# Two-layer compressed interaction network with pooled features and a dense tower

A Trainium2 kernel in raw Bass, and a series of changes to it. Each change is traced through the code, then its result is given.

The batch is worked in chunks of 512 columns, 128 batch rows by four embedding dimensions, with eight chunks to a block of rows. For each block GpSimd gathers embeddings, the scalar engine regroups them, the tensor engine transposes them into `turn_ps`, which is `prev_ps[:, 1, :]`, and the result goes through `xt_stage` to the DRAM scratch `xt`, from which the sync engine loads replicated copies. The vector engine multiplies pairs into `prod`, the scalar engine rounds them into `hi`, the vector engine forms `lo`, and the tensor engine accumulates three passes into `acc0` or `acc1`; GpSimd makes the remaining layer-1 products in `whole` and the pooled sums. A dense tower follows the last chunk. Every order between engines, and, apart from the tensor engine's accumulating matmuls, between instructions of one engine that share a buffer, comes from hand-placed semaphore counts such as `product_ready`, `xt_staged` and `prev_in_psum`.

## The inputs

The reference program's inputs, by name, type and shape:

~~~text
dense_ctx: float32 [512, 16]
ids: int32 [512, 32]
tbl_0: float32 [1250, 32]
tbl_1: float32 [12500, 32]
tbl_2: float32 [1250, 32]
tbl_3: float32 [1000, 32]
tbl_4: float32 [125000, 32]
tbl_5: float32 [1000, 32]
tbl_6: float32 [12500, 32]
tbl_7: float32 [1250, 32]
tbl_8: float32 [12500, 32]
tbl_9: float32 [12500, 32]
tbl_10: float32 [1000, 32]
tbl_11: float32 [1250, 32]
tbl_12: float32 [125000, 32]
tbl_13: float32 [12500, 32]
tbl_14: float32 [125000, 32]
tbl_15: float32 [1000, 32]
tbl_16: float32 [125000, 32]
tbl_17: float32 [1250, 32]
tbl_18: float32 [12500, 32]
tbl_19: float32 [125000, 32]
tbl_20: float32 [125000, 32]
tbl_21: float32 [12500, 32]
tbl_22: float32 [1000, 32]
tbl_23: float32 [1250, 32]
tbl_24: float32 [125000, 32]
tbl_25: float32 [1250, 32]
tbl_26: float32 [1250, 32]
tbl_27: float32 [1250, 32]
tbl_28: float32 [1250, 32]
tbl_29: float32 [1000, 32]
tbl_30: float32 [1000, 32]
tbl_31: float32 [1000, 32]
W_top1: float32 [272, 512]
b_top1: float32 [512]
W_top2: float32 [512, 256]
b_top2: float32 [256]
W_top3: float32 [256, 1]
L0_rec_filter_0: float32 [1, 1024, 128]
L0_rec_filter_1: float32 [1, 4096, 128]
~~~

## The kernel

This version passes the check below.

~~~python
from contextlib import ExitStack
import concourse.bass as bass
from concourse import mybir
ALU = mybir.AluOpType
ACT = mybir.ActivationFunctionType
F32 = mybir.dt.float32
F32R = mybir.dt.float32r
I32 = mybir.dt.int32
P = 128
N_IN_FLIGHT = 4
def cin_tower(nc, dense_ctx, ids, tables, W_top1, b_top1, W_top2, b_top2, W_top3,
              filter_0, filter_1, eye, fold_scale, out):
    B, D_CTX = dense_ctx.shape
    F = ids.shape[1]
    D = tables[0].shape[1]
    N = filter_0.shape[2]
    H1 = W_top1.shape[1]
    H2 = W_top2.shape[1]
    BT = B // P
    DC = 4
    C = DC * P
    CPB = D // DC
    CHUNKS = BT * CPB
    ROWS = F + 16
    KT = 4
    J = N // 32
    G = F // 4
    GS = G // 2
    L1_PAIRS = J * GS // 2
    L0_PAIRS = KT // 2
    PAIRS = L1_PAIRS + L0_PAIRS
    R = N_IN_FLIGHT
    assert (F, D, N, B % P) == (32, 32, 128, 0)
    assert (2 * PAIRS) % R == 0 and (2 * L0_PAIRS) % R == 0 and L1_PAIRS % R == 0
    xt = nc.dram_tensor("xt_scratch", (CHUNKS, ROWS, C), F32).ap()
    w0_mm = nc.dram_tensor("w0_second_index_twice", (F, 2 * F, N), F32).ap()
    w0_hh = nc.dram_tensor("w0_first_index_twice", (2 * F, F, N), F32).ap()
    CH = ROWS * C
    with ExitStack() as ctx:
        def sb(name, shape, dt=F32):
            return ctx.enter_context(nc.sbuf_tensor(name, shape, dt))
        def psum(name, shape):
            return ctx.enter_context(nc.psum_tensor(name, shape, F32))
        def sem(name):
            return ctx.enter_context(nc.semaphore(name))
        acc0 = psum("acc0", [P, C])
        acc1 = psum("acc1", [P, C])
        prev_ps = psum("prev_ps", [P, 2, C])
        turn_ps = prev_ps[:, 1, :]
        prod = psum("prod", [P, 2, 2, C])
        identity = sb("identity", [P, P])
        halves = sb("halves", [P, 1])
        idx = sb("idx", [P, F], I32)
        emb = sb("emb", [P, F * D])
        emb_sorted = sb("emb_sorted", [P, CPB, F * DC])
        xt_stage = sb("xt_stage", [P, CPB, P])
        xa = sb("xa", [P, 2, G, C])
        xb = sb("xb", [P, KT, C])
        xm = sb("xm", [P, C])
        x16 = sb("x16", [16, 2, C])
        prev = sb("prev", [P, 2, C])
        prev_rep = sb("prev_rep", [P, 2, J, C])
        relu1 = sb("relu1", [P, 2, C])
        hi = sb("hi", [P, R, 2, C], F32R)
        lo = sb("lo", [P, R, 2, C], F32R)
        whole = sb("whole", [P, R, 2, C])
        small = sb("small", [16, C])
        small_hi = sb("small_hi", [16, C], F32R)
        small_lo = sb("small_lo", [16, C], F32R)
        w1_raw = sb("w1_raw", [P, J, GS, N])
        w1_hi = sb("w1_hi", [P, J, GS, N], F32R)
        w1_lo = sb("w1_lo", [P, J, GS, N], F32R)
        w1_whole = sb("w1_whole", [P, J, G - GS, N])
        w0_a = sb("w0_a", [P, KT, N])
        w0_b = sb("w0_b", [P, KT, N])
        w0_hi = sb("w0_hi", [P, KT, N], F32R)
        w0_lo = sb("w0_lo", [P, KT, N], F32R)
        w16_a = sb("w16_a", [16, N])
        w16_b = sb("w16_b", [16, N])
        w16_hi = sb("w16_hi", [16, N], F32R)
        w16_lo = sb("w16_lo", [16, N], F32R)
        sum0 = sb("sum0", [P, C])
        sum1 = sb("sum1", [P, C])
        half_sum = sb("half_sum", [P, 2, 2 * P])
        pooled0 = sb("pooled0", [P, BT, P])
        pooled1 = sb("pooled1", [P, BT + 1, P])
        ctx_in = sb("ctx_in", [P, BT, D_CTX])
        ctx_t = sb("ctx_t", [D_CTX, B])
        wt1_sb = sb("wt1_sb", [P, 2, H1])
        wt1_ctx = sb("wt1_ctx", [D_CTX, H1])
        wt2_sb = sb("wt2_sb", [P, H1 // P, H2])
        wt3_sb = sb("wt3_sb", [P, H2 // P])
        bt1_sb = sb("bt1_sb", [P, H1 // P])
        bt2_sb = sb("bt2_sb", [P, H2 // P])
        h1 = xa[:, 0, 0:H1 // P, :]
        h2 = xa[:, 1, 0:H2 // P, :]
        y = small[0:1, :]
        ids_loaded = sem("ids_loaded")
        consts_loaded = sem("consts_loaded")
        w0_doubled = sem("w0_doubled")
        w0_loaded = sem("w0_loaded")
        w1_loaded = sem("w1_loaded")
        tower_loaded = sem("tower_loaded")
        w0_folded = sem("w0_folded")
        w_hi_ready = sem("w_hi_ready")
        w_lo_ready = sem("w_lo_ready")
        gathered = sem("gathered")
        sorted_d = sem("sorted_d")
        transposed = sem("transposed")
        xt_staged = sem("xt_staged")
        xt_written = sem("xt_written")
        l0_loaded = sem("l0_loaded")
        xa_loaded = [sem(f"xa_loaded_{q}") for q in range(2)]
        prev_replicated = [sem(f"prev_replicated_{q}") for q in range(2)]
        prev_in_psum = sem("prev_in_psum")
        product_ready = sem("product_ready")
        hi_ready = sem("hi_ready")
        lo_ready = sem("lo_ready")
        split_used = sem("split_used")
        small_ready = sem("small_ready")
        small_hi_ready = sem("small_hi_ready")
        small_lo_ready = sem("small_lo_ready")
        whole_ready = sem("whole_ready")
        whole_free = sem("whole_free")
        l0_done = sem("l0_done")
        l0_evacuated = sem("l0_evacuated")
        l1_cleared = sem("l1_cleared")
        l1_evacuated = sem("l1_evacuated")
        summed0 = sem("summed0")
        summed1 = sem("summed1")
        folded0 = sem("folded0")
        folded1 = sem("folded1")
        ctx_turned = sem("ctx_turned")
        ctx_ready = sem("ctx_ready")
        tower_mm = sem("tower_mm")
        tower_relu = sem("tower_relu")
        y_ready = sem("y_ready")
        y_written = sem("y_written")
        def split_base(c):
            return 2 * L0_PAIRS + PAIRS * c
        LAST_BASE = split_base(CHUNKS - 2) + L1_PAIRS
        def loop_chunks(eng, body, prep, begin=None):
            with eng.Fori(0, BT - 1) as bt:
                if begin:
                    begin(bt + 1)
                with eng.Fori(0, CPB // 2 - 1) as pair:
                    body(bt * (CPB // 2) + pair)
                prep(bt + 1)
                body(bt * (CPB // 2) + (CPB // 2 - 1))
            with eng.Fori((BT - 1) * (CPB // 2), CHUNKS // 2 - 1) as half:
                body(half)
        def dram(tensor, offset, dims):
            return bass.AP(tensor.tensor, offset, dims)
        block = ctx.enter_context(nc.Block())
        @block.sync
        def _(sp):
            sp.dma_start(idx[:], ids[0:P, :]).then_inc(ids_loaded, 16)
            sp.dma_start(identity[:], eye).then_inc(consts_loaded, 16)
            sp.dma_start(halves[:], fold_scale).then_inc(consts_loaded, 16)
            sp.dma_start(ctx_in[:], dense_ctx.rearrange("(t p) f -> p t f", p=P)).then_inc(consts_loaded, 16)
            for j in range(J):
                for g in range(G):
                    dst = w1_raw[:, j, g, :] if g < GS else w1_whole[:, j, g - GS, :]
                    src = dram(filter_1, (g * N + 32 * j) * N, [[N, 32], [G * N * N, 4], [1, N]])
                    sp.dma_start(dst, src).then_inc(w1_loaded, 16)
            def work_out(x):
                return sp.snap(sp.to_reg(x))
            def load_ids(bt):
                at = bt * (P * F) if isinstance(bt, int) else work_out(bt * (P * F))
                sp.dma_start(idx[:], dram(ids, at, [[F, P], [1, F]])).then_inc(ids_loaded, 16)
            def write_xt(bt):
                value = int if isinstance(bt, int) else work_out
                first = bt * (CPB * CH)
                staged, written = value(2 * bt + 2), value(32 * bt + 32)
                sp.wait_ge(xt_staged, staged)
                sp.dma_start(dram(xt, first, [[P, P], [CH, CPB], [1, P]]), xt_stage[:]).then_inc(xt_written, 16)
                sp.dma_start(dram(xt, first + F * C, [[P, 64], [CH, CPB], [1, P]]),
                             xt_stage[0:64]).then_inc(xt_written, 16)
                sp.wait_ge(xt_written, written)
            def load_l0(at):
                sp.dma_start(xb[:], dram(xt, at, [[C, F], [KT * C, 4], [1, KT * C]])).then_inc(l0_loaded, 16)
                sp.dma_start(xm[:], dram(xt, at, [[C, F], [0, 4], [1, C]])).then_inc(l0_loaded, 16)
                sp.dma_start(x16[:], dram(xt, at, [[C, 16], [16 * C, 2], [1, C]])).then_inc(l0_loaded, 16)
            def load_xa(at, q):
                sp.dma_start(xa[:, q], dram(xt, at, [[0, 32], [G * C, 4], [1, G * C]])).then_inc(
                    xa_loaded[q], 16)
            def replicate_prev(q):
                for j in range(J):
                    part = prev[32 * j:32 * (j + 1), q, :]
                    src = bass.AP(part.tensor, part.offset, [list(part.ap[0]), [0, 4], [1, C]])
                    sp.dma_start(prev_rep[:, q, j, :], src).then_inc(prev_replicated[q], 16)
            write_xt(0)
            load_l0(0)
            load_xa(0, 0)
            sp.wait_ge(small_ready, 1)
            load_l0(CH)
            load_xa(CH, 1)
            sp.wait_ge(l0_evacuated, 1)
            replicate_prev(0)
            def two_chunks(it, last=False):
                value = int if last else work_out
                for par in range(2):
                    c = 2 * it + par
                    next_but_one = (c + 2) * CH
                    c_plus_2, prev_copies = value(c + 2), value(J * c)
                    wholes, wholes_after = value(L1_PAIRS * c), value(L1_PAIRS * (c + 1))
                    products_after = value(split_base(c) + L1_PAIRS)
                    if not last:
                        sp.wait_ge(small_ready, c_plus_2)
                        load_l0(next_but_one)
                    if not (last and par):
                        sp.wait_ge(l0_evacuated, c_plus_2)
                        sp.wait_ge(prev_in_psum, prev_copies)
                        sp.wait_ge(whole_ready, wholes)
                        replicate_prev(1 - par)
                    if not last:
                        sp.wait_ge(product_ready, products_after)
                        sp.wait_ge(whole_ready, wholes_after)
                        load_xa(next_but_one, par)
            loop_chunks(sp, two_chunks, write_xt, load_ids)
            two_chunks(CHUNKS // 2 - 1, last=True)
            sp.wait_ge(y_ready, 1)
            sp.dma_start(out.rearrange("b o -> o b"), y).then_inc(y_written, 16)
            sp.wait_ge(y_written, 16)
        @block.gpsimd
        def _(pool):
            def gather(fields):
                for f in fields:
                    pool.indirect_dma_start(
                        emb[:, D * f:D * (f + 1)], None, tables[f],
                        bass.IndirectOffsetOnAxis(ap=idx[:, f:f + 1], axis=0)).then_inc(gathered, 16)
            pool.wait_ge(ids_loaded, 16)
            gather(range(F))
            pool.memset(sum1[:], 0.0).then_inc(summed1, 1)
            def fold(which, total, summed, count, folded, before, dst):
                pool.wait_ge(summed, count)
                pool.tensor_tensor(half_sum[:, which, :], total[:, 0:2 * P], total[:, 2 * P:C],
                                   ALU.add).then_inc(folded, 1)
                pool.wait_ge(folded, before + 1)
                pool.tensor_tensor(dst, half_sum[:, which, 0:P], half_sum[:, which, P:2 * P],
                                   ALU.add).then_inc(folded, 1)
            def chunk(bt, dg, gathers):
                c = bt * CPB + dg
                par = dg % 2
                for k in range(L1_PAIRS):
                    j, g = k // (GS // 2), GS + 2 * (k % (GS // 2))
                    if k == 0:
                        pool.wait_ge(xa_loaded[par], 16 * (bt * (CPB // 2) + dg // 2 + 1))
                        pool.wait_ge(prev_replicated[par], 16 * J * (bt * (CPB // 2) + dg // 2 + 1))
                    pool.wait_ge(whole_free, L1_PAIRS * c + k + 1)
                    pool.tensor_tensor(
                        whole[:, k % R], xa[:, par, g:g + 2, :],
                        prev_rep[:, par, j, None, :].to_broadcast([P, 2, C]), ALU.mult).then_inc(whole_ready, 1)
                    if gathers:
                        gather(gathers[k * len(gathers) // L1_PAIRS:(k + 1) * len(gathers) // L1_PAIRS])
                    if k == 2 and dg != 1:
                        pool.wait_ge(l1_evacuated, c + 1)
                        if dg == 2:
                            pool.wait_ge(folded1, 2 * bt + 2)
                            pool.tensor_tensor(sum1[:], relu1[:, 0, :], relu1[:, 1, :], ALU.add).then_inc(summed1, 2)
                        else:
                            pool.wait_ge(summed1, c + 1)
                            pool.tensor_tensor(sum1[:], sum1[:], relu1[:, par, :], ALU.add).then_inc(summed1, 1)
                        if dg == 0:
                            fold(1, sum1, summed1, c + 2, folded1, 2 * bt, pooled1[:, bt, :])
                    if k == 5 and dg != CPB - 1:
                        pool.wait_ge(l0_evacuated, c + 2)
                        if dg == 0:
                            pool.wait_ge(folded0, 2 * bt)
                            pool.tensor_tensor(sum0[:], prev[:, 0, :], prev[:, 1, :], ALU.add).then_inc(summed0, 2)
                        else:
                            pool.wait_ge(summed0, c + 1)
                            pool.tensor_tensor(sum0[:], sum0[:], prev[:, 1 - par, :], ALU.add).then_inc(summed0, 1)
                        if dg == CPB - 2:
                            fold(0, sum0, summed0, c + 2, folded0, 2 * bt, pooled0[:, bt, :])
            with pool.Fori(0, BT - 1) as bt:
                pool.wait_ge(ids_loaded, 16 * (bt + 2))
                pool.wait_ge(sorted_d, bt + 1)
                for dg in range(CPB):
                    lot = F // (CPB // 2)
                    chunk(bt, dg, range(lot * dg, lot * (dg + 1)) if dg < CPB // 2 else None)
            for dg in range(CPB):
                chunk(BT - 1, dg, None)
            pool.wait_ge(l1_evacuated, CHUNKS + 1)
            pool.wait_ge(summed1, CHUNKS + 1)
            pool.tensor_tensor(sum1[:], sum1[:], relu1[:, 0, :], ALU.add).then_inc(summed1, 1)
            fold(1, sum1, summed1, CHUNKS + 2, folded1, 2 * BT, pooled1[:, BT, :])
        @block.scalar
        def _(act):
            for r in range(2):
                act.dma_start(dram(w0_mm, r * F * N, [[2 * F * N, F], [1, F * N]]),
                              dram(filter_0, 0, [[F * N, F], [1, F * N]])).then_inc(w0_doubled, 16)
                act.dma_start(dram(w0_hh, r * F * F * N, [[F * N, F], [1, F * N]]),
                              dram(filter_0, 0, [[F * N, F], [1, F * N]])).then_inc(w0_doubled, 16)
            act.dma_start(w16_a[:], dram(filter_0, 16 * N, [[(F + 1) * N, 16], [1, N]])).then_inc(w0_loaded, 16)
            act.dma_start(w16_b[:], dram(filter_0, 16 * F * N, [[(F + 1) * N, 16], [1, N]])).then_inc(w0_loaded, 16)
            act.wait_ge(w0_doubled, 64)
            act.dma_start(w0_a[:], dram(w0_mm, 0, [[(2 * F + 1) * N, F], [KT * N, 4], [1, KT * N]])).then_inc(
                w0_loaded, 16)
            for t in range(KT):
                act.dma_start(w0_b[:, t, :], dram(w0_hh, t * F * N, [[(F + 1) * N, F], [KT * F * N, 4], [1, N]])
                              ).then_inc(w0_loaded, 16)
            act.dma_start(wt1_sb[:], W_top1[0:2 * P, :].rearrange("(t p) n -> p t n", p=P)).then_inc(tower_loaded, 16)
            act.dma_start(wt1_ctx[:], W_top1[2 * N:2 * N + D_CTX, :]).then_inc(tower_loaded, 16)
            act.dma_start(wt2_sb[:], W_top2.rearrange("(t p) n -> p t n", p=P)).then_inc(tower_loaded, 16)
            with nc.allow_non_contiguous_dma(reason="a few hundred words, once"):
                act.dma_start(wt3_sb[:], W_top3.rearrange("(t p) n -> p (t n)", p=P)).then_inc(tower_loaded, 16)
                act.dma_start(bt1_sb[:], b_top1.rearrange("(t p) -> p t", p=P)).then_inc(tower_loaded, 16)
                act.dma_start(bt2_sb[:], b_top2.rearrange("(t p) -> p t", p=P)).then_inc(tower_loaded, 16)
            act.wait_ge(w0_folded, 3)
            act.activation(w0_hi[:], w0_a[:], ACT.Copy).then_inc(w_hi_ready, 1)
            act.activation(w16_hi[:], w16_a[:], ACT.Copy).then_inc(w_hi_ready, 1)
            act.wait_ge(w1_loaded, 16 * J * G)
            act.activation(w1_hi[:], w1_raw[:], ACT.Copy).then_inc(w_hi_ready, 1)
            act.wait_ge(ctx_turned, 1)
            act.activation(ctx_t[:], acc0[0:D_CTX, :], ACT.Copy).then_inc(ctx_ready, 1)
            def stage_xt(bt):
                act.wait_ge(gathered, 16 * F * (bt + 1))
                act.wait_ge(transposed, 2 * bt)
                act.activation(emb_sorted[:].rearrange("b g (h d) -> b g h d", h=F),
                               emb[:].rearrange("b (h g d) -> b g h d", h=F, g=CPB),
                               ACT.Copy).then_inc(sorted_d, 1)
                for half in range(2):
                    act.wait_ge(transposed, 2 * bt + half + 1)
                    if half == 0:
                        act.wait_ge(xt_written, 32 * bt)
                    act.activation(xt_stage[:, 4 * half:4 * half + 4, :], turn_ps, ACT.Copy).then_inc(xt_staged, 1)
                act.wait_ge(xt_staged, 2 * bt + 2)
            def split_high(n, slot):
                act.wait_ge(product_ready, n + 1)
                act.activation(hi[:, slot % R], prod[:, slot % 2], ACT.Copy).then_inc(hi_ready, 1)
            def small_high(c):
                act.wait_ge(small_ready, c + 1)
                act.activation(small_hi[:], small[:], ACT.Copy).then_inc(small_hi_ready, 1)
            def relu_l0(c, q):
                act.wait_ge(l0_done, c + 1)
                act.activation(prev[:, q, :], acc0[:], ACT.Relu).then_inc(l0_evacuated, 1)
            stage_xt(0)
            for c in range(2):
                if c == 1:
                    act.wait_ge(small_lo_ready, 1)
                    act.wait_ge(l0_done, 1)
                for k in range(L0_PAIRS):
                    split_high(L0_PAIRS * c + k, L0_PAIRS * c + k)
                small_high(c)
                if c == 0:
                    relu_l0(0, 0)
            act.wait_ge(prev_replicated[0], 16 * J)
            act.activation(prev_ps[:, 0, :], prev_rep[:, 0, 0, :], ACT.Copy).then_inc(prev_in_psum, 1)
            def chunk(it, par, base, last):
                c = 2 * it + par
                b0 = PAIRS * par if not last else (PAIRS * 0 if par == 0 else L1_PAIRS)
                for k in range(L1_PAIRS):
                    if k % 2 == 0:
                        j = k // 2 + 1
                        if j < J:
                            act.wait_ge(product_ready, base + k if k else base - L0_PAIRS)
                            act.activation(prev_ps[:, j % 2, :], prev_rep[:, par, j, :], ACT.Copy).then_inc(
                                prev_in_psum, 1)
                        elif not (last and par):
                            act.wait_ge(product_ready, base + k)
                            act.wait_ge(prev_replicated[1 - par], 16 * J * (it + 1 + par))
                            act.activation(prev_ps[:, 0, :], prev_rep[:, 1 - par, 0, :], ACT.Copy).then_inc(
                                prev_in_psum, 1)
                    act.wait_ge(split_used, base + k - R + 1)
                    split_high(base + k, b0 + k)
                    if k == 1:
                        act.wait_ge(l1_cleared, 1)
                        act.wait_ge(whole_free, L1_PAIRS * c + R)
                        act.wait_ge(summed1, c)
                        act.activation(relu1[:, par, :], acc1[:], ACT.Relu).then_inc(l1_evacuated, 1)
                    if k == 3 and not (last and par):
                        act.wait_ge(prev_replicated[1 - par], 16 * J * (it + par))
                        act.wait_ge(summed0, c)
                        relu_l0(c + 1, 1 - par)
                if not last:
                    for k in range(L1_PAIRS, PAIRS):
                        act.wait_ge(split_used, base + k - R + 1)
                        split_high(base + k, b0 + k)
                    act.wait_ge(l0_done, c + 2)
                    small_high(c + 2)
            def two_chunks(it):
                for par in range(2):
                    chunk(it, par, split_base(2 * it + par), False)
            loop_chunks(act, two_chunks, stage_xt)
            chunk(CHUNKS // 2 - 1, 0, split_base(CHUNKS - 2), True)
            chunk(CHUNKS // 2 - 1, 1, LAST_BASE, True)
            act.wait_ge(whole_free, L1_PAIRS * CHUNKS + R)
            act.wait_ge(summed1, CHUNKS)
            act.activation(relu1[:, 0, :], acc1[:], ACT.Relu).then_inc(l1_evacuated, 1)
            act.wait_ge(tower_loaded, 16 * 6)
            for q in range(H1 // P):
                act.wait_ge(tower_mm, q + 1)
                act.activation(h1[:, q, :], prod[:, q // 2, q % 2, :], ACT.Relu,
                               bias=bt1_sb[:, q:q + 1]).then_inc(tower_relu, 1)
            for q in range(H2 // P):
                act.wait_ge(tower_mm, H1 // P + q + 1)
                act.activation(h2[:, q, :], prev_ps[:, q, :], ACT.Relu,
                               bias=bt2_sb[:, q:q + 1]).then_inc(tower_relu, 1)
            act.wait_ge(tower_mm, H1 // P + H2 // P + 1)
            act.activation(y, acc0[0:1, :], ACT.Copy).then_inc(y_ready, 1)
        @block.vector
        def _(dve):
            dve.memset(acc1[:], 0.0).then_inc(l1_cleared, 1)
            dve.wait_ge(consts_loaded, 48)
            dve.wait_ge(w0_loaded, 16 * (3 + KT))
            dve.tensor_tensor(w0_a[:], w0_a[:], w0_b[:], ALU.add).then_inc(w0_folded, 1)
            dve.tensor_tensor(w16_a[:], w16_a[:], w16_b[:], ALU.add).then_inc(w0_folded, 1)
            dve.wait_ge(w0_folded, 2)
            dve.tensor_scalar(w0_a[:, 0, :], w0_a[:, 0, :], halves[:, 0:1], None, ALU.mult).then_inc(w0_folded, 1)
            dve.wait_ge(w0_folded, 3)
            dve.wait_ge(w_hi_ready, 2)
            dve.tensor_tensor(w0_lo[:], w0_a[:], w0_hi[:].bitcast(F32), ALU.subtract).then_inc(w_lo_ready, 1)
            dve.tensor_tensor(w16_lo[:], w16_a[:], w16_hi[:].bitcast(F32), ALU.subtract).then_inc(w_lo_ready, 1)
            dve.wait_ge(w_hi_ready, 3)
            dve.tensor_tensor(w1_lo[:], w1_raw[:], w1_hi[:].bitcast(F32), ALU.subtract).then_inc(w_lo_ready, 1)
            def low(n, slot):
                dve.wait_ge(hi_ready, n + 1)
                dve.tensor_tensor(lo[:, slot % R], prod[:, slot % 2], hi[:, slot % R].bitcast(F32),
                                  ALU.subtract).then_inc(lo_ready, 1)
            def product_l0(t, slot):
                dve.tensor_tensor(prod[:, slot % 2], xb[:, 2 * t:2 * t + 2, :],
                                  xm[:, None, :].to_broadcast([P, 2, C]), ALU.mult).then_inc(product_ready, 1)
            def small_product():
                dve.tensor_tensor(small[:], x16[:, 0, :], x16[:, 1, :], ALU.mult).then_inc(small_ready, 1)
            def small_low(c):
                dve.wait_ge(small_hi_ready, c + 1)
                dve.tensor_tensor(small_lo[:], small[:], small_hi[:].bitcast(F32),
                                  ALU.subtract).then_inc(small_lo_ready, 1)
            for c in range(2):
                n = L0_PAIRS * c
                dve.wait_ge(l0_loaded, 48 * (c + 1))
                if c:
                    dve.wait_ge(lo_ready, n)
                    dve.wait_ge(small_lo_ready, 1)
                product_l0(0, n)
                product_l0(1, n + 1)
                if c:
                    dve.wait_ge(l0_done, 1)
                small_product()
                low(n, n)
                low(n + 1, n + 1)
                small_low(c)
            def chunk(it, par, base, last):
                c = 2 * it + par
                b0 = PAIRS * par if not last else (PAIRS * 0 if par == 0 else L1_PAIRS)
                pairs = L1_PAIRS if last else PAIRS
                dve.wait_ge(xa_loaded[par], 16 * (it + 1))
                for k in range(pairs):
                    dve.wait_ge(lo_ready, base + k - 1)
                    if k < L1_PAIRS:
                        j, g = k // 2, 2 * (k % 2)
                        if k % 2 == 0:
                            dve.wait_ge(prev_in_psum, J * c + j + 1)
                        dve.tensor_tensor(prod[:, (b0 + k) % 2], xa[:, par, g:g + 2, :],
                                          prev_ps[:, j % 2, None, :].to_broadcast([P, 2, C]),
                                          ALU.mult).then_inc(product_ready, 1)
                    else:
                        if k == L1_PAIRS:
                            dve.wait_ge(l0_loaded, 48 * (c + 3))
                        product_l0(k - L1_PAIRS, b0 + k)
                    if k:
                        dve.wait_ge(split_used, base + k - R)
                        low(base + k - 1, b0 + k - 1)
                if not last:
                    dve.wait_ge(small_lo_ready, c + 2)
                    small_product()
                dve.wait_ge(split_used, base + pairs - R)
                low(base + pairs - 1, b0 + pairs - 1)
                if not last:
                    dve.wait_ge(l0_done, c + 2)
                    small_low(c + 2)
            with dve.Fori(0, CHUNKS // 2 - 1) as it:
                for par in range(2):
                    chunk(it, par, split_base(2 * it + par), False)
            chunk(CHUNKS // 2 - 1, 0, split_base(CHUNKS - 2), True)
            chunk(CHUNKS // 2 - 1, 1, LAST_BASE, True)
        @block.tensor
        def _(pe):
            pe.sem_inc(whole_free, R)
            pe.wait_ge(consts_loaded, 48)
            for t in range(BT):
                turn = pe.transpose(acc0[0:D_CTX, P * t:P * (t + 1)], ctx_in[:, t, :], identity[:])
            turn.then_inc(ctx_turned, 1)
            pe.wait_ge(ctx_ready, 1)
            def transpose_x(bt):
                pe.wait_ge(sorted_d, bt + 1)
                for half in range(2):
                    if half == 1:
                        pe.wait_ge(xt_staged, 2 * bt + 1)
                    for q in range(4):
                        turn = pe.transpose(turn_ps[:, P * q:P * (q + 1)], emb_sorted[:, 4 * half + q, :], identity[:])
                    turn.then_inc(transposed, 1)
            def three_passes(acc, w_hi, w_lo, v_hi, v_lo, start, stop):
                pe.matmul(acc, w_hi, v_hi, start=start, stop=False)
                pe.matmul(acc, w_hi, v_lo, start=False, stop=False)
                return pe.matmul(acc, w_lo, v_hi, start=False, stop=stop)
            def layer0(c, n, slot):
                for t in range(KT):
                    if t % 2 == 0:
                        pe.wait_ge(lo_ready, n + t // 2 + 1)
                    s = (slot + t // 2) % R
                    mm = three_passes(acc0[:], w0_hi[:, t, :], w0_lo[:, t, :], hi[:, s, t % 2, :],
                                      lo[:, s, t % 2, :], t == 0, False)
                    if t % 2 == 1:
                        mm.then_inc(split_used, 1)
                pe.wait_ge(small_lo_ready, c + 1)
                three_passes(acc0[:], w16_hi[:], w16_lo[:], small_hi[:], small_lo[:], False, True).then_inc(
                    l0_done, 1)
            transpose_x(0)
            pe.wait_ge(w_lo_ready, 3)
            layer0(0, 0, 0)
            pe.wait_ge(l0_evacuated, 1)
            layer0(1, L0_PAIRS, L0_PAIRS)
            def chunk(it, par, base, last):
                c = 2 * it + par
                b0 = PAIRS * par if not last else (PAIRS * 0 if par == 0 else L1_PAIRS)
                pe.wait_ge(l1_evacuated, c + 1)
                for k in range(L1_PAIRS):
                    j, g = k // 2, 2 * (k % 2)
                    s = (b0 + k) % R
                    pe.wait_ge(lo_ready, base + k + 1)
                    for u in range(2):
                        mm = three_passes(acc1[:], w1_hi[:, j, g + u, :], w1_lo[:, j, g + u, :],
                                          hi[:, s, u, :], lo[:, s, u, :], k == 0 and u == 0, False)
                    mm.then_inc(split_used, 1)
                    pe.wait_ge(whole_ready, L1_PAIRS * c + k + 1)
                    for u in range(2):
                        mm = pe.matmul(acc1[:], w1_whole[:, j, g + u, :], whole[:, k % R, u, :],
                                       start=False, stop=k == L1_PAIRS - 1 and u == 1)
                    mm.then_inc(whole_free, 1)
                if not last:
                    pe.wait_ge(l0_evacuated, c + 2)
                    layer0(c + 2, base + L1_PAIRS, b0 + L1_PAIRS)
            def two_chunks(it):
                for par in range(2):
                    chunk(it, par, split_base(2 * it + par), False)
            def prep(bt):
                pe.wait_ge(product_ready, split_base(bt * CPB) + (L1_PAIRS - 3 * PAIRS))
                transpose_x(bt)
            loop_chunks(pe, two_chunks, prep)
            chunk(CHUNKS // 2 - 1, 0, split_base(CHUNKS - 2), True)
            chunk(CHUNKS // 2 - 1, 1, LAST_BASE, True)
            pe.wait_ge(tower_loaded, 16 * 6)
            pe.wait_ge(folded1, 2 * BT + 2)
            for q in range(H1 // P):
                cols = slice(P * q, P * (q + 1))
                a = prod[:, q // 2, q % 2, :]
                pe.matmul(a, wt1_sb[:, 0, cols], pooled0[:], start=True, stop=False)
                pe.matmul(a, wt1_ctx[:, cols], ctx_t[:], start=False, stop=False)
                pe.matmul(a, wt1_sb[:, 1, cols], pooled1[:, 1:BT + 1, :], start=False, stop=True).then_inc(tower_mm, 1)
            for q in range(H2 // P):
                for t in range(H1 // P):
                    pe.wait_ge(tower_relu, t + 1)
                    mm = pe.matmul(prev_ps[:, q, :], wt2_sb[:, t, P * q:P * (q + 1)], h1[:, t, :],
                                   start=t == 0, stop=t == H1 // P - 1)
                mm.then_inc(tower_mm, 1)
            for t in range(H2 // P):
                pe.wait_ge(tower_relu, H1 // P + t + 1)
                mm = pe.matmul(acc0[0:1, :], wt3_sb[:, t:t + 1], h2[:, t, :], start=t == 0, stop=t == H2 // P - 1)
            mm.then_inc(tower_mm, 1)
def kernel(**inputs):
    import numpy as np
    import concourse.bacc as bacc
    from concourse.bass_utils import run_bass_kernel_spmd
    nc = bacc.Bacc("TRN2", target_bir_lowering=False, num_devices=1)
    arrays = {}
    def given(name, a):
        arrays[f"in_{name}"] = np.ascontiguousarray(a)
        a = arrays[f"in_{name}"]
        return nc.dram_tensor(f"in_{name}", a.shape, mybir.dt.from_np(a.dtype), kind="ExternalInput").ap()
    n_fields = inputs["ids"].shape[1]
    scale = np.ones((P, 1), np.float32)
    scale[::4] = 0.5
    args = [given("dense_ctx", inputs["dense_ctx"]), given("ids", inputs["ids"]),
            [given(f"tbl_{f}", inputs[f"tbl_{f}"]) for f in range(n_fields)]]
    args += [given(n, inputs[n]) for n in ("W_top1", "b_top1", "W_top2", "b_top2", "W_top3",
                                           "L0_rec_filter_0", "L0_rec_filter_1")]
    args += [given("eye", np.eye(P, dtype=np.float32)), given("fold_scale", scale)]
    y = nc.dram_tensor("y", (inputs["ids"].shape[0], 1), F32, kind="ExternalOutput").ap()
    cin_tower(nc, *args, y)
    r = run_bass_kernel_spmd(nc, [arrays], core_ids=[0])
    return r.results[0]["y"]
~~~

## The check

Each version is built for the chip and then run in the instruction-level simulator with its race detector on. The run must end, and the outputs must be finite and agree with the reference within bounds. A version can fail by a data race (a PSUM bank conflict among them), a semaphore race, a deadlock, NaN or inf, wrong values, a read of memory that it has not written, or a refusal by the build. The simulator fills memory that was never written with NaN and refuses most reads of bytes that still belong to an earlier tile.

## Change 1, to the kernel above

~~~diff
--- before.py
+++ after.py
@@ -170,11 +170,11 @@
                 sp.dma_start(idx[:], dram(ids, at, [[F, P], [1, F]])).then_inc(ids_loaded, 16)
             def write_xt(bt):
                 value = int if isinstance(bt, int) else work_out
-                first = bt * (CPB * CH)
+                first, first_again = value(bt * (CPB * CH)), value(bt * (CPB * CH) + F * C)
                 staged, written = value(2 * bt + 2), value(32 * bt + 32)
                 sp.wait_ge(xt_staged, staged)
                 sp.dma_start(dram(xt, first, [[P, P], [CH, CPB], [1, P]]), xt_stage[:]).then_inc(xt_written, 16)
-                sp.dma_start(dram(xt, first + F * C, [[P, 64], [CH, CPB], [1, P]]),
+                sp.dma_start(dram(xt, first_again, [[P, 64], [CH, CPB], [1, P]]),
                              xt_stage[0:64]).then_inc(xt_written, 16)
                 sp.wait_ge(xt_written, written)
             def load_l0(at):
@@ -201,7 +201,7 @@
                 value = int if last else work_out
                 for par in range(2):
                     c = 2 * it + par
-                    next_but_one = (c + 2) * CH
+                    next_but_one = value((c + 2) * CH)
                     c_plus_2, prev_copies = value(c + 2), value(J * c)
                     wholes, wholes_after = value(L1_PAIRS * c), value(L1_PAIRS * (c + 1))
                     products_after = value(split_base(c) + L1_PAIRS)
~~~

The change passes the `xt` offsets in `write_xt` (`first`, `first_again`) and `two_chunks` (`next_but_one`) through `value`, so inside loops each becomes a snapped SP register ahead of the waits. Two things are to be checked: whether SP has registers for every value that `work_out` keeps live at once, and whether each `dma_start` addresses the same `xt` element as the inline expression did in every iteration.

Each `par` of `two_chunks` makes six values: `next_but_one`, `c_plus_2`, `prev_copies`, `wholes`, `wholes_after` and `products_after`. An inline address is also lowered to a register where `load_l0` issues its transfers, and the other five all have uses after that point, so six were already needed there. `load_xa` is the last use, so the second `par` starts afresh. Within the loops `write_xt` keeps four values and stands in the outer one, with one counter instead of two. The peak of six values and two counters does not rise.

`CH` is 48 × 512 = 24,576, and `CPB * CH` is 196,608. For block 1, `first` is 196,608 and `first_again` 212,992, which is `first + F * C`; 128 partitions of 128 words fill the 16,384 words between them. With c = 0, `next_but_one` is 49,152, the start of chunk 2. Every trip snaps new values from its own counter, and each `wait_ge` still stands before its `dma_start`. In `write_xt(0)` the values are the integers 0 and 16,384. Every transfer addresses the same elements.

Verdict: it passes the check.

Result: the version passed the check.

## Change 2, to the kernel above

~~~diff
--- before.py
+++ after.py
@@ -325,7 +325,6 @@
                     if half == 0:
                         act.wait_ge(xt_written, 32 * bt)
                     act.activation(xt_stage[:, 4 * half:4 * half + 4, :], turn_ps, ACT.Copy).then_inc(xt_staged, 1)
-                act.wait_ge(xt_staged, 2 * bt + 2)
             def split_high(n, slot):
                 act.wait_ge(product_ready, n + 1)
                 act.activation(hi[:, slot % R], prod[:, slot % 2], ACT.Copy).then_inc(hi_ready, 1)
~~~

The change removes the wait at the end of `stage_xt`, where the scalar engine waited for its own two copies into `xt_stage` to be counted in `xt_staged`. Two things are to be checked: whether `write_xt` still reads `xt_stage` only after both halves have landed, and whether the second copy's read of `turn_ps` is ordered before every later write to `prev_ps[:, 1, :]`.

Each half's copy into `xt_stage` adds 1 to `xt_staged` on completion, and `write_xt` waits on the sync engine for `2 * bt + 2`. For block 1 the count stands at 2 from block 0, so 4 needs both copies, and both transfers are behind that wait. This place holds.

`turn_ps` is `prev_ps[:, 1, :]`. In the first outer trip the scalar engine runs `stage_xt(1)` and then chunk 6, with `base` 64. At k = 0, j = 1, it waits for `product_ready` of `base - L0_PAIRS` = 62 and copies `prev_rep[:, par, j, :]` into `prev_ps[:, 1, :]`. In chunk 5 `split_high` had already waited for 64, so 62 says nothing about the second copy. The wait on `transposed` for 4 covers only the first copy, through the tensor engine's wait for `xt_staged` of 3.

So the write follows the second copy's read by queue position alone, which the race detector does not accept. The Trainium skill's "PSUM — Partial Sum Buffer" gives ScalarE a strict FIFO queue, so a chip would start the read ahead of the write; the check's rule is what breaks.

Verdict: it fails with a data race.

Result: the version failed with a data race.

~~~text
RaceCondition: Single-core race (core 0)
WRITE(prev_ps) without proper synchronization with prior op READ(prev_ps) which is Activation instruction #137, but this WRITE is only synchronized with Activation instructions through #136.
Prior Instruction I-1510 : ACT Activation wait:S[transposed]>=R[Activation_tmp_1507] out=[dt.float32@xt_stage_set+512:[[1024, 128], [1, 512]]] in=[dt.float32@prev_ps_set+512:[[1024, 128], [1, 512]], 0, 1, 0] func=ActivationFunctionType.Copy  update:S[xt_staged]++1
Current Instruction I-1522 : ACT Activation wait:S[product_ready]>=R[Activation_tmp_1519] out=[dt.float32@prev_ps_set+512:[[1024, 128], [1, 512]]] in=[dt.float32@prev_rep_set+512:[[4096, 128], [1, 512]], 0, 1, 0] func=ActivationFunctionType.Copy  update:S[prev_in_psum]++1
~~~

## Change 3, on top of change 1

~~~diff
--- before.py
+++ after.py
@@ -325,7 +325,6 @@
                     if half == 0:
                         act.wait_ge(xt_written, 32 * bt)
                     act.activation(xt_stage[:, 4 * half:4 * half + 4, :], turn_ps, ACT.Copy).then_inc(xt_staged, 1)
-                act.wait_ge(xt_staged, 2 * bt + 2)
             def split_high(n, slot):
                 act.wait_ge(product_ready, n + 1)
                 act.activation(hi[:, slot % R], prod[:, slot % 2], ACT.Copy).then_inc(hi_ready, 1)
~~~

With the `xt` offsets of `write_xt` and `two_chunks` held in snapped registers, the change removes the scalar engine's closing wait on `xt_staged` in `stage_xt`. Two things are to be checked: whether the next write to `prev_ps[:, 1, :]`, by scalar or tensor engine, follows the last read of `turn_ps`, and whether both transfers in `write_xt` start only after `xt_staged` counts both halves.

The tensor engine next writes `turn_ps` in `transpose_x(2)`, behind `sorted_d` of 3. The sync engine passes `xt_staged` of 4 in `write_xt(1)` before `load_ids(2)`; from there `ids_loaded`, the gathers and `gathered` lead to that `sorted_d`, so this writer comes after the last read.

The scalar engine writes the plane sooner. After the half-1 copy of `stage_xt(1)` its next instruction belongs to chunk 6, `base` 64: `act.activation(prev_ps[:, j % 2, :], prev_rep[:, par, j, :], ACT.Copy)` with j = 1. Its wait is `product_ready` of 62, the end of chunk 5's layer-1 products. The scalar work that those needed all comes before `stage_xt(1)`. No count that the scalar engine has waited on by then includes the half-1 copy, so its read of `prev_ps[:, 1, :]` and this write are unordered for the race detector. ScalarE's FIFO queue would start the read first on a chip; the check's rule is broken.

In `write_xt`, `first` and `first_again` are only numbers worked out early. `sp.wait_ge(xt_staged, staged)` with 2 × 1 + 2 = 4 still precedes both transfers. The race remains.

Verdict: it fails with a data race.

Result: the version failed with a data race.

~~~text
RaceCondition: Single-core race (core 0)
WRITE(prev_ps) without proper synchronization with prior op READ(prev_ps) which is Activation instruction #137, but this WRITE is only synchronized with Activation instructions through #136.
Prior Instruction I-1526 : ACT Activation wait:S[transposed]>=R[Activation_tmp_1523] out=[dt.float32@xt_stage_set+512:[[1024, 128], [1, 512]]] in=[dt.float32@prev_ps_set+512:[[1024, 128], [1, 512]], 0, 1, 0] func=ActivationFunctionType.Copy  update:S[xt_staged]++1
Current Instruction I-1538 : ACT Activation wait:S[product_ready]>=R[Activation_tmp_1535] out=[dt.float32@prev_ps_set+512:[[1024, 128], [1, 512]]] in=[dt.float32@prev_rep_set+512:[[4096, 128], [1, 512]], 0, 1, 0] func=ActivationFunctionType.Copy  update:S[prev_in_psum]++1
~~~

## Change 4, on top of change 1

~~~diff
--- before.py
+++ after.py
@@ -201,7 +201,7 @@
                 value = int if last else work_out
                 for par in range(2):
                     c = 2 * it + par
-                    next_but_one = value((c + 2) * CH)
+                    next_but_one = (c + 2) * CH
                     c_plus_2, prev_copies = value(c + 2), value(J * c)
                     wholes, wholes_after = value(L1_PAIRS * c), value(L1_PAIRS * (c + 1))
                     products_after = value(split_base(c) + L1_PAIRS)
@@ -325,7 +325,6 @@
                     if half == 0:
                         act.wait_ge(xt_written, 32 * bt)
                     act.activation(xt_stage[:, 4 * half:4 * half + 4, :], turn_ps, ACT.Copy).then_inc(xt_staged, 1)
-                act.wait_ge(xt_staged, 2 * bt + 2)
             def split_high(n, slot):
                 act.wait_ge(product_ready, n + 1)
                 act.activation(hi[:, slot % R], prod[:, slot % 2], ACT.Copy).then_inc(hi_ready, 1)
~~~

The change returns `next_but_one` to an inline expression, leaves `first` and `first_again` in registers, and removes the scalar engine's closing wait on `xt_staged` in `stage_xt`. Two things are to be checked: whether `load_l0` and `load_xa` address the right chunk of `xt` within SP's registers, and whether the last read of `turn_ps` is ordered before `prev_ps[:, 1, :]` is written again.

`next_but_one` is `(c + 2) * CH` with `CH` = 24,576, used by three transfers of `load_l0` and one of `load_xa`. With it = 0 and `par` 0 it is 49,152, the start of chunk 2. The counter does not change within a trip, so each use gives the same address. Where `load_l0` issues, five snapped values are still needed and the address makes a sixth, as many as the snapped form holds. This place is sound.

In `stage_xt(1)` the half-1 copy waits for `transposed` of 4 and reads `prev_ps[:, 1, :]`, adding the fourth `xt_staged`. The scalar engine waits on that count nowhere before chunk 6. There, with `base` 64, k = 0 and j = 1, the wait is `product_ready` of 62, which chunk 5's last `split_high` had already exceeded by waiting for 64. The copy from `prev_rep` then overwrites `prev_ps[:, 1, :]`.

Only queue position separates that write from the read, and the race detector wants a completion that was waited for. A chip, with ScalarE's strict FIFO, would have started the read first, yet under the check this is a data race on `prev_ps`.

Verdict: it fails with a data race.

Result: the version failed with a data race.

~~~text
RaceCondition: Single-core race (core 0)
WRITE(prev_ps) without proper synchronization with prior op READ(prev_ps) which is Activation instruction #137, but this WRITE is only synchronized with Activation instructions through #136.
Prior Instruction I-1514 : ACT Activation wait:S[transposed]>=R[Activation_tmp_1511] out=[dt.float32@xt_stage_set+512:[[1024, 128], [1, 512]]] in=[dt.float32@prev_ps_set+512:[[1024, 128], [1, 512]], 0, 1, 0] func=ActivationFunctionType.Copy  update:S[xt_staged]++1
Current Instruction I-1526 : ACT Activation wait:S[product_ready]>=R[Activation_tmp_1523] out=[dt.float32@prev_ps_set+512:[[1024, 128], [1, 512]]] in=[dt.float32@prev_rep_set+512:[[4096, 128], [1, 512]], 0, 1, 0] func=ActivationFunctionType.Copy  update:S[prev_in_psum]++1
~~~
